# A change to a kernel

A Trainium2 kernel in Tile. Each change is traced through the code before it is run; then its result is given, and at the end why.

## The inputs

The reference program's inputs, by name, type and shape:

~~~text
x: float32 [6250, 256]
src: int32 [100000]
dst: int32 [100000]
edge_attr_64: float32 [100000, 64]
L0_gnn_We: float32 [64, 256]
L0_gnn_be: float32 [256]
L0_gnn_W1: float32 [256, 256]
L0_gnn_b1: float32 [256]
L0_gnn_W2: float32 [256, 256]
L0_gnn_b2: float32 [256]
L0_gnn_gamma: float32 [256]
L0_gnn_beta: float32 [256]
L0_mix_ln1_w: float32 [256]
L0_mix_ln1_b: float32 [256]
L0_mix_Wx: float32 [256, 256]
L0_mix_bx: float32 [256]
L0_mix_Wq: float32 [32, 32]
L0_mix_Wk: float32 [32, 32]
L0_mix_Wv: float32 [32, 32]
L0_mix_Wo: float32 [256, 256]
L0_mix_bo: float32 [256]
L0_mix_ln2_w: float32 [256]
L0_mix_ln2_b: float32 [256]
L0_mix_W1: float32 [1024, 256]
L0_mix_b1: float32 [1024]
L0_mix_W2: float32 [256, 1024]
L0_mix_b2: float32 [256]
L0_ffn_W_gat: float32 [256, 16]
L0_ffn_att_src: float32 [4, 4]
L0_ffn_att_dst: float32 [4, 4]
L0_ffn_b_gat: float32 [16]
L0_ffn_ln_gamma: float32 [16]
L0_ffn_ln_beta: float32 [16]
L0_ffn_W1: float32 [4, 256, 512]
L0_ffn_b1: float32 [4, 512]
L0_ffn_W2: float32 [4, 512, 256]
L0_ffn_b2: float32 [4, 256]
L0_ffn_edge_index: int32 [2, 131072]
~~~

## The kernel

This version passes the check below. Parts that the changes do not touch are left out, as marked.

~~~python
from contextlib import ExitStack
import concourse.bass as bass
import concourse.tile as tile
from concourse import mybir
from concourse.masks import make_identity
from concourse._compat import with_exitstack
F32 = mybir.dt.float32
BF = mybir.dt.bfloat16
I32 = mybir.dt.int32
AF = mybir.ActivationFunctionType
OP = mybir.AluOpType
AX = mybir.AxisListType
PSUM = bass.MemoryType.PSUM
DRAM = bass.MemoryType.DRAM
P = 128
D = 256
KD = D // P
EDIM = 64
MH = 1024
MC = MH // P
NX = 4
XH = 512
XC = XH // P
NH = 4
NC16 = NH * NX
ROW = NC16 + NH
KHI = 64
KEYS = KHI * P
EPS = 1e-5
BIG = 1e30
GW = 4
EG = 8
HALF = EG // 2
AHEAD = 2
HG = 8
KEYBIT = 1 << 29
CW = 64
SURE = 12 * CW * P
@with_exitstack
def gps_layer_kernel(ctx: ExitStack, tc: tile.TileContext, a: dict, out: bass.AP):
    nc = tc.nc
    N = a["x"].shape[0]
    NQ = a["eaQ"].shape[0]
    NE = a["gat_dst"].shape[0]
    NT = (N + P - 1) // P
    NG = (NT + GW - 1) // GW
    NU = NQ * EG
    NUE = a["srcT"].shape[1]
    assert NUE % 2 == 0 and NU - EG < NUE <= NU
    CG = NE // P
    assert NE % P == 0 and NT <= KHI and N <= KEYS
    def rows(t):
        return min(P, N - t * P)
    def group(g):
        t0 = g * GW
        nt = min(GW, NT - t0)
        return t0, nt, min(GW * P, N - t0 * P)
    def parts(t0, nt):
        full = sum(rows(t0 + i) == P for i in range(nt))
        got = [(P, 0, full)] if full else []
        if full < nt:
            got.append((rows(t0 + full), full, 1))
        return got
    const = ctx.enter_context(tc.tile_pool(name="const", bufs=1))
    dram = ctx.enter_context(tc.tile_pool(name="scratch", bufs=1, space=DRAM))
    psum = ExitStack()
    general = [psum.enter_context(tc.tile_pool(name="psum", bufs=5, space=PSUM))]
    pmsg = psum.enter_context(tc.tile_pool(name="pmsg", bufs=1, space=PSUM))
    pwin = psum.enter_context(tc.tile_pool(name="pwin", bufs=1, space=PSUM))
    def bank(name):
        return general[0].tile([P, 512], F32, tag="bank", name=name)
    ident = const.tile([P, P], F32, name="ident")
    make_identity(nc, ident)
    jmp = const.tile([P, P], F32, name="jmp")
    nc.gpsimd.iota(jmp, pattern=[[1, P]], base=0, channel_multiplier=-1, allow_small_or_imprecise_dtypes=True)
    below = const.tile([P, P], F32, name="below")
    nc.vector.tensor_scalar(below, jmp, 0.0, None, op0=OP.is_lt)
    above = const.tile([P, P], F32, name="above")
    nc.vector.tensor_scalar(above, jmp, 0.0, None, op0=OP.is_gt)
    iotaf = const.tile([P, P], F32, name="iotaf")
    nc.gpsimd.iota(iotaf, pattern=[[1, P]], base=0, channel_multiplier=0, allow_small_or_imprecise_dtypes=True)
    iotah = const.tile([P, P], F32, name="iotah")
# ... lines 83 to 86 left out
    pcol = const.tile([P, 1], F32, name="pcol")
    nc.gpsimd.iota(pcol, pattern=[[1, 1]], base=0, channel_multiplier=1, allow_small_or_imprecise_dtypes=True)
    ones = const.tile([P, P], F32, name="ones")
    nc.vector.memset(ones, 1.0)
    eps = const.tile([P, 1], F32, name="eps")
    nc.vector.memset(eps, EPS)
    blocks = const.tile([P, P], F32, name="blocks")
# ... lines 94 to 96 left out
    def load(name, shape, pool=const, eng=None):
        t = pool.tile(shape, a[name].dtype, name="w_" + name)
        src = a[name]
        if len(shape) == 3 and len(src.shape) == 2:
            src = src.rearrange("(k p) n -> p k n", p=P)
        (eng or nc.sync).dma_start(t, src)
        return t
    def load_row(name, n, r=P):
        t = const.tile([r, n], F32, name="r_" + name)
        src = a[name]
        nc.sync.dma_start(t, bass.AP(tensor=src.tensor, offset=src.offset, ap=[[0, r], [1, n]]))
        return t
    def load(name, shape, pool=const, eng=None):
        t = pool.tile(shape, a[name].dtype, name="w_" + name)
        src = a[name]
        if len(shape) == 3 and len(src.shape) == 2:
            src = src.rearrange("(k p) n -> p k n", p=P)
        (eng or nc.scalar).dma_start(t, src)
        return t
    def load_row(name, n, pool=const, col0=0):
        t = pool.tile([P, n], F32, name="r_" + name)
        src = a[name]
        nc.scalar.dma_start(t, bass.AP(tensor=src.tensor, offset=src.offset, ap=[[0, P], [1, n]]))
        return t
    tab_all = const.tile([P, NT, ROW], F32, name="tab_all")
    adst_all = const.tile([P, NT, 8], F32, name="adst_all")
    gate = const.tile([P, NT, NX], F32, name="gate")
    has = const.tile([P, KHI], F32, name="has")
    start_i = const.tile([P, KHI], I32, name="start_i")
    end_i = const.tile([P, KHI], I32, name="end_i")
    live = const.tile([P, 1], I32, name="live")
    hif = const.tile([P, CG], BF, name="hif")
    lof = const.tile([P, CG], BF, name="lof")
    xn_d = dram.tile([N, D], F32, name="xn_d")
    xb_d = dram.tile([N, D], F32, name="xb_d")
    xmT_d = dram.tile([NG, P, KD, GW * P], F32, name="xmT_d")
    x1_d = dram.tile([N, D], F32, name="x1_d")
    xlT_d = dram.tile([NG, P, KD, GW * P], F32, name="xlT_d")
    tab_d = dram.tile([N, ROW], F32, name="tab_d")
    late_d = dram.tile([N + P, D], F32, name="late_d")
    st_d = dram.tile([NE + P, 8], F32, name="st_d")
    srt_d = dram.tile([NE], I32, name="srt_d")
    sum_d = dram.tile([NE, ROW + NH], F32, name="sum_d")
    y_d = dram.tile([NG, P, NX, GW, D], F32, name="y_d")
    def layernorm(pool, src, dst, t0, nt):
        st = pool.tile([P, GW, 6], F32, tag="ln_st", name="ln_st")
        mv = pool.tile([P, GW, 2], F32, tag="ln_mv", name="ln_mv")
        rs = pool.tile([P, GW], F32, tag="ln_rs", name="ln_rs")
# ... lines 145 to 153 left out
    def transpose_group(src, t0, nt, evict):
        for k in range(KD):
            ps = bank("tr")
            for i in range(nt):
                r = rows(t0 + i)
                nc.tensor.transpose(ps[:, i * P:i * P + r], src[:r, i, k * P:(k + 1) * P], ident[:r, :r])
            evict(k, ps)
    def node_rows(ap, t0, r, f, n):
        b = (t0 + f) * P
        return ap[b:b + (n - 1) * P + r, :].rearrange("(t p) d -> p t d", p=r)
    def load_nodes(pool, tag, ap, t0, nt, bufs=None):
        t = pool.tile([P, GW, D], F32, tag=tag, name=tag, bufs=bufs)
        for r, f, n in parts(t0, nt):
            nc.sync.dma_start(t[:r, f:f + n, :], node_rows(ap, t0, r, f, n))
        return t
    res = ctx.enter_context(ExitStack())
    eb = res.enter_context(tc.tile_pool(name="edge_b", bufs=1))
    with tc.tile_pool(name="pa", bufs=4) as pa:
        be = load_row("be", D, eb)
        for g in range(NG):
            t0, nt, cols = group(g)
            xt = load_nodes(pa, "xt", a["x"], t0, nt)
            xn = pa.tile([P, GW, D], F32, tag="xn", name="xn")
# ... lines 177 to 182 left out
    WIN = P // 2
    srcI = eb.tile([P, NUE], I32, name="srcI")
    nc.scalar.dma_start(srcI, a["srcT"])
    we = eb.tile([P, D], F32, name="we")
    for h in range(2):
        nc.scalar.dma_start(we[h * EDIM:(h + 1) * EDIM, :], a["We"])
    rel = eb.tile([P, NU], F32, name="rel")
    early = ExitStack()
    ep = early.enter_context(tc.tile_pool(name="edge_p", bufs=1))
    dstI = ep.tile([P, NUE], I32, name="dstI")
    nc.scalar.dma_start(dstI, a["dstT"])
    base = ep.tile([P, NU], F32, name="base")
    nc.gpsimd.iota(base, pattern=[[WIN, NQ], [0, EG]], base=-WIN, channel_multiplier=0,
                   allow_small_or_imprecise_dtypes=True)
    dstF = ep.tile([P, NU], F32, name="dstF")
# ... lines 198 to 200 left out
    late = ep.tile([P, NU], F32, name="late")
# ... lines 202 to 206 left out
    anyp = ep.tile([P, 1], F32, name="anyp")
    nc.vector.tensor_reduce(anyp, late, AX.X, OP.add)
    with tc.tile_pool(name="zero", bufs=1) as zp:
        ZW = 2048
        zf = zp.tile([P, ZW], F32, name="zf")
# ... lines 212 to 217 left out
    def tile_ok(u):
        return HALF <= u < NUE
    def edge_half(ea, i):
        s, h, j = i // 4, i // 2 % 2, i % 2
        c = (2 * s + j) * P
        return ea[h * EDIM:(h + 1) * EDIM, c:c + P], we[h * EDIM:(h + 1) * EDIM, :]
    def gather_src(xg, u):
        nc.gpsimd.indirect_dma_start(
            out=xg, out_offset=None, in_=xb_d[:, :],
            in_offset=bass.IndirectOffsetOnAxis(ap=srcI[:, u:u + 1], axis=0))
    pa_ = bank("any")
    nc.tensor.matmul(pa_[0:1, 0:1], anyp, ones[:, 0:1], start=True, stop=True)
    anyi = ep.tile([1, 1], I32, name="anyi")
    nc.vector.tensor_copy(anyi, pa_[0:1, 0:1])
    n_late = nc.values_load(anyi[0:1, 0:1], min_val=0, max_val=NU * P)
    with tc.If(n_late > 0):
        with tc.tile_pool(name="late", bufs=2) as lp:
            todump = lp.tile([P, NU], F32, name="todump", bufs=1)
            nc.vector.tensor_scalar(todump, dstF, -1.0, float(N), op0=OP.mult, op1=OP.add)
            nc.vector.tensor_scalar(todump, todump, pcol, None, op0=OP.add)
            for q in range(NQ):
                ea = lp.tile([P, HALF * P], F32, tag="ea", name="ea")
                nc.sync.dma_start(ea, a["eaQ"][q])
                for i in range(EG):
# ... lines 242 to 244 left out
                    xg = lp.tile([P, D], F32, tag="xg", name="xg")
# ... lines 246 to 249 left out
                    m = lp.tile([P, D], F32, tag="m", name="m")
# ... lines 251 to 254 left out
                    S = lp.tile([P, P], F32, tag="S", name="S")
                    nc.vector.tensor_scalar(S, pt[:, :P], dstF[:, u:u + 1], None, op0=OP.is_equal)
                    B = lp.tile([P, P], F32, tag="B", name="B")
                    nc.vector.tensor_tensor(B, S, below, OP.mult)
                    cnt = lp.tile([P, 1], F32, tag="cnt", name="cnt")
# ... lines 260 to 263 left out
                    idx = lp.tile([P, 1], I32, tag="idx", name="idx")
# ... lines 265 to 267 left out
                    ag = lp.tile([P, D], F32, tag="ag", name="ag")
# ... lines 269 to 275 left out
    resid = res.enter_context(tc.tile_pool(name="resid", bufs=1))
# ... lines 277 to 280 left out
    bdq = resid.tile([P, P], F32, name="bdq")
    bdkv = resid.tile([P, 2, P], F32, name="bdkv")
# ... lines 283 to 311 left out
    wmid = resid.tile([P, KD, D], F32, name="wmid")
    kmx = resid.tile([P, KD, NG], F32, name="kmx")
    kmax = resid.tile([P, KD], F32, name="kmax")
    kmr = resid.tile([P, KD, P], F32, name="kmr")
    kva = resid.tile([P, KD, P + 1], F32, name="kva")
    rk = res.enter_context(tc.tile_pool(name="rank_b", bufs=1))
    assert CG == 1024 and NE == P * CG and N <= KEYS == 1 << 13
    keys = [rk.tile([P, CG], F32, name=f"key{i}") for i in range(2)]
    with tc.tile_pool(name="split", bufs=1) as sp:
        si = sp.tile([P, CG], I32, name="si")
        nc.scalar.dma_start(si, a["gat_src"].rearrange("(p c) -> p c", p=P))
        nc.vector.tensor_scalar(si, si, float(N - 1), None, op0=OP.min)
        di = sp.tile([P, CG], I32, name="di")
        nc.scalar.dma_start(di, a["gat_dst"].rearrange("(p c) -> p c", p=P))
        nc.vector.tensor_scalar(di, di, float(KEYS - 1), None, op0=OP.min)
        ti = sp.tile([P, CG], I32, name="ti")
# ... lines 328 to 333 left out
    pi = rk.tile([P, 1], I32, name="pi")
    nc.vector.tensor_copy(pi, pcol)
    bits = rk.tile([P, 7], F32, name="bits")
    for j in range(7):
        bi = rk.tile([P, 1], I32, name=f"bi{j}")
        nc.vector.tensor_scalar(bi, pi, j, 1, op0=OP.logical_shift_right, op1=OP.bitwise_and)
        nc.vector.tensor_copy(bits[:, j:j + 1], bi)
    sg = rk.tile([P, 7], F32, name="sg")
    nc.vector.tensor_scalar(sg, bits, -2.0, 1.0, op0=OP.mult, op1=OP.add)
    nsg = rk.tile([P, 1], F32, name="nsg")
    nc.vector.tensor_scalar(nsg, sg[:, 0:1], -1.0, None, op0=OP.mult)
    turn = rk.tile([P, 7], F32, name="turn")
# ... lines 346 to 348 left out
        def stage(x, y, d):
            xv = x.rearrange("p (b t d) -> p b t d", t=2, d=d)
            yv = y.rearrange("p (b t d) -> p b t d", t=2, d=d)
            nc.vector.tensor_tensor(yv[:, :, 0, :], xv[:, :, 0, :], xv[:, :, 1, :], OP.min)
            nc.vector.tensor_tensor(yv[:, :, 1, :], xv[:, :, 0, :], xv[:, :, 1, :], OP.max)
        def swap(x, y):
            for h in range(2):
                ps = bank("srt")
                for b in range(4):
                    c = (4 * h + b) * P
                    nc.tensor.transpose(ps[:, b * P:(b + 1) * P], x[:, c:c + P], ident)
                nc.scalar.activation(y[:, h * 512:(h + 1) * 512], ps[:, :512], AF.Copy)
# ... lines 361 to 395 left out
    pd = res.enter_context(tc.tile_pool(name="pd", bufs=2))
    zs, hms = {}, {}
    def first_mix(g):
        t0, nt, cols = group(g)
        xn = load_nodes(pd, "xn", xn_d, t0, nt)
        y = pd.tile([P, GW, D], F32, tag="y", name="y")
        layernorm(pd, xn, y, t0, nt)
        yT = pd.tile([P, KD, GW * P], F32, tag="chT", name="yT", bufs=4)
# ... lines 404 to 406 left out
        xm = pd.tile([P, KD, GW * P], F32, tag="xm", name="xm", bufs=2)
# ... lines 408 to 418 left out
    def load_xm(g, cols):
        xm = pd.tile([P, KD, GW * P], F32, tag="xm", name="xm", bufs=2)
        nc.sync.dma_start(xm[:, :, :cols], xmT_d[g, :, :, :cols])
        return xm
    def k_rows():
        nc.vector.tensor_reduce(kmax, kmx, AX.X, OP.max)
        pr = bank("kmr")
        for o in range(KD):
            nc.tensor.matmul(pr[:, o * P:(o + 1) * P], kmax[:, o:o + 1].to_broadcast([P, P]), ident,
                             start=True, stop=True)
        nc.vector.tensor_copy(kmr, pr[:, :KD * P].rearrange("p (k c) -> p k c", k=KD))
        yield 2
    def second_mix(g):
        t0, nt, cols = group(g)
        xm = load_xm(g, cols)
        ek = pd.tile([P, GW, D], F32, tag="y", name="ek").rearrange("p t (k c) -> p t k c", k=KD)
        va = pd.tile([P, GW, KD, P + 1], F32, tag="va", name="va", bufs=1)
# ... lines 436 to 459 left out
    def mid_weights():
        for o in range(KD):
            rd = pd.tile([P, 1], F32, tag="rd", name="rd")
            nc.vector.reciprocal(rd, kva[:, o, P:P + 1])
            kn = pd.tile([P, P], F32, tag="kn", name="kn")
# ... lines 465 to 467 left out
            knT = pd.tile([P, P], F32, tag="knT", name="knT")
# ... lines 469 to 473 left out
    def third_mix(g):
        t0, nt, cols = group(g)
        xm = load_xm(g, cols)
        xn = load_nodes(pd, "xn", xn_d, t0, nt)
        hm = pd.tile([P, GW, D], F32, tag="hm", name="hm")
        hms[g] = hm, xn
        for i in range(nt):
# ... lines 481 to 485 left out
            mx = pd.tile([P, 8], F32, tag="qmx", name="qmx")
            nc.vector.tensor_reduce(mx[:r], pv[:r], AX.X, OP.max)
            q = pd.tile([P, 8, 32], F32, tag="q", name="q", bufs=3)
            nc.vector.tensor_tensor(q[:r], pv[:r], mx[:r].unsqueeze(2).to_broadcast([r, 8, 32]), OP.subtract)
            nc.scalar.activation(q[:r], q[:r], AF.Exp)
            sm = pd.tile([P, 8], F32, tag="qsm", name="qsm")
# ... lines 492 to 498 left out
            qT = pd.tile([P, KD, P], F32, tag="qT", name="qT", bufs=3)
# ... lines 500 to 506 left out
        y = pd.tile([P, GW, D], F32, tag="y", name="y")
        layernorm(pd, hm, y, t0, nt)
        yT = pd.tile([P, KD, GW * P], F32, tag="chT", name="yT", bufs=4)
# ... lines 510 to 512 left out
        hT = pd.tile([P, MC, GW * P], F32, tag="hT", name="hT", bufs=1)
# ... lines 514 to 527 left out
    def graph_mlp(g):
        t0, nt, cols = group(g)
# ... lines 530 to 533 left out
        zT = pd.tile([P, KD, GW * P], F32, tag="chT", name="zT", bufs=4)
        transpose_group(z, t0, nt, lambda k, ps: nc.scalar.activation(zT[:, k, :cols], ps[:, :cols], AF.Copy))
        yield 2 * nt
        h1 = pd.tile([P, KD, GW * P], F32, tag="chT", name="h1", bufs=4)
# ... lines 538 to 562 left out
        y = pd.tile([P, GW, D], F32, tag="y", name="y")
        layernorm(pd, v, y, t0, nt)
        lT = pd.tile([P, KD, GW * P], F32, tag="chT", name="lT", bufs=4)
# ... lines 566 to 576 left out
        for r, f, n in pts:
            s = (slice(0, r), slice(t0 + f, t0 + f + n))
            pr_ = pd.tile([P, GW, NC16], F32, tag="pr", name="pr_")
# ... lines 580 to 603 left out
    WORK = (6 + 2 + 6 + 8 + 2 + 32 + 2 + 4 + 4 + 2 + 1) * NT
    ew = res.enter_context(tc.tile_pool(name="edge_w", bufs=3))
    def sums(g):
        t0, nt, cols = group(g)
        z = load_nodes(ew, "z", xn_d, t0, nt)
        zl = load_nodes(ew, "zl", late_d, t0, nt, bufs=1)
        for r, f, n in parts(t0, nt):
            s = (slice(0, r), slice(f, f + n))
            nc.vector.tensor_add(z[s], z[s], zl[s])
        zs[g] = z
    def add_sums(pw, k, p0, p1):
        if not 0 <= k < NT:
            return
        p1 = min(p1, rows(k))
        if p0 < p1:
            z = zs[k // GW]
            nc.vector.tensor_add(z[p0:p1, k % GW, :], z[p0:p1, k % GW, :], pw[p0:p1, :D])
    def block(q):
        ea = ew.tile([P, HALF * P], F32, tag="ea", name="ea")
        nc.sync.dma_start(ea, a["eaQ"][q])
        S = ew.tile([P, EG, P], F32, tag="S", name="S", bufs=2)
        slots = iotaf if q % 2 else iotah
        nc.vector.tensor_tensor(S, slots.unsqueeze(1).to_broadcast([P, EG, P]),
                                rel[:, q * EG:(q + 1) * EG].unsqueeze(2).to_broadcast([P, EG, P]), OP.is_equal)
        return ea, S
    def gather_four(u):
        xg = ew.tile([P, HALF, D], F32, tag="xg", name="xg", bufs=AHEAD + 1)
        for j in range(HALF):
            if tile_ok(u + j):
                gather_src(xg[:, j, :], u + j)
        return xg
    def block_messages(q, ea, xgs):
        ms = {}
        for s in range(2):
# ... lines 638 to 641 left out
            ps = pmsg.tile([P, HALF, D], F32, tag="msg", name="msg")
# ... lines 643 to 645 left out
            m = ew.tile([P, HALF, D], F32, tag="m", name="m", bufs=3)
# ... lines 647 to 650 left out
    def block_sums(q, S, ms):
        pw = pwin.tile([P, 512], F32, tag="win", name="win")
        todo = [i for i in range(EG) if tile_ok(q * EG + i)]
        for i in todo:
            nc.tensor.matmul(pw[:, :D], S[:, i, :], ms[i // 4][:, i % 4, :],
                             start=i == todo[0], stop=i == todo[-1])
        if q % 2:
            add_sums(pw, q // 2, 0, P)
        else:
            add_sums(pw, q // 2 - 1, P // 2, P)
            add_sums(pw, q // 2, 0, P // 2)
# ... lines 662 to 666 left out
    done, blocked, before = 0, None, None
    for u in heads[:AHEAD]:
        xgs[u] = gather_four(u)
    gathered = min(AHEAD, len(heads))
# ... lines 671 to 685 left out
        before = (q, S, ms) if q < NQ else None
# ... lines 687 to 696 left out
    for _ in sorting:
        pass
    srcS = rk.tile([P, CG], I32, name="srcS")
    nc.vector.tensor_scalar(srcS, keys[0].bitcast(I32), KEYS - 1, None, op0=OP.bitwise_and)
    nc.sync.dma_start(srt_d.rearrange("(p c) -> p c", p=P), srcS)
    firstd = rk.tile([P, 1], I32, name="firstd")
    nc.vector.tensor_scalar(firstd, keys[0].bitcast(I32)[:, 0:1], 13, KEYS - 1,
                            op0=OP.logical_shift_right, op1=OP.bitwise_and)
    nc.vector.tensor_scalar(live, firstd, float(N), None, op0=OP.is_lt)
    res.close()
    psum.close()
    general[0] = ctx.enter_context(tc.tile_pool(name="psum2", bufs=8, space=PSUM))
    ROWM = ROW + NH
    chunks = [(o, CW) for o in range(0, SURE, CW * P)] + [(o, CW // 2) for o in range(SURE, NE, CW // 2 * P)]
    sec = ctx.enter_context(ExitStack())
    pe = sec.enter_context(tc.tile_pool(name="pe", bufs=1))
    pc = sec.enter_context(tc.tile_pool(name="pc", bufs=3))
    srcs = pe.tile([P, CG], I32, name="srcs")
# ... lines 715 to 718 left out
    car = [pe.tile([ROW, 1], F32, name=f"car{i}") for i in range(3)]
    for c, v in zip(car, (0.0, -BIG, 0.0)):
        nc.vector.memset(c, v)
    def gather_rows(o, w):
        G = pc.tile([P, w, ROWM], F32, tag=f"G{w}", name="G", bufs=6 if w == CW else 3)
        for c in range(w):
            nc.gpsimd.indirect_dma_start(
                out=G[:, c, :ROW], out_offset=None, in_=tab_d[:, :],
                in_offset=bass.IndirectOffsetOnAxis(ap=srcs[:, place[o] + c:place[o] + c + 1], axis=0))
        return G
    def carried(T, DD, k, op0, op1, before):
        ps = bank("cT")
        nc.tensor.transpose(ps[:k, :P], T[:, :k], ident)
        nc.tensor.transpose(ps[:k, P:2 * P], DD[:, :k], ident)
        td = pc.tile([ROW, 2 * P], F32, tag="td", name="td")
        nc.vector.tensor_copy(td[:k, :], ps[:k, :2 * P])
        run = pc.tile([ROW, P + 1], F32, tag="run", name="run")
        nc.vector.tensor_copy(run[:k, 0:1], before[:k, :])
        nc.vector.tensor_tensor_scan(run[:k, 1:], td[:k, P:], td[:k, :P], before[:k, :], op0=op0, op1=op1)
        nc.vector.tensor_copy(before[:k, :], run[:k, P:P + 1])
        pb = bank("cB")
        nc.tensor.transpose(pb[:, :k], run[:k, :P], ident[:k, :k])
        cr = pc.tile([P, ROW], F32, tag="cr", name="cr")
        nc.vector.tensor_copy(cr[:, :k], pb[:, :k])
        return cr
    def attend(o, w, G):
        A = pc.tile([P, w, 8], F32, tag=f"A{w}", name="A")
        nc.sync.dma_start(A, st_d[o:o + w * P, :].rearrange("(p w) k -> p w k", p=P))
        def tl(name, *shape):
            return pc.tile([P] + list(shape), F32, tag=f"{name}{w}", name=name, bufs=2)
        keep = tl("keep", w)
        nc.vector.tensor_scalar(keep, A[:, :, NH], -1.0, 1.0, op0=OP.mult, op1=OP.add)
        nb = tl("nb", w)
        nc.vector.tensor_scalar(nb, A[:, :, NH], -BIG, None, op0=OP.mult)
        nf = tl("nf", 1)
        nc.vector.tensor_reduce(nf, keep, AX.X, OP.min)
        nfb = tl("nfb", 1)
        nc.vector.tensor_scalar(nfb, nf, BIG, -BIG, op0=OP.mult, op1=OP.add)
        T = tl("T", ROW)
        DD = tl("DD", ROW)
        S = tl("S", ROW, w)
        for h in range(NH):
            nc.vector.tensor_tensor_scan(S[:, h, :], keep, A[:, :, h], 0.0, op0=OP.mult, op1=OP.add)
        nc.vector.tensor_copy(T[:, :NH], S[:, :NH, w - 1])
        nc.vector.tensor_copy(DD[:, :NH], nf.to_broadcast([P, NH]))
        ca = carried(T, DD, NH, OP.mult, OP.add, car[0])
        for h in range(NH):
            nc.vector.tensor_tensor_scan(S[:, h, :], keep, A[:, :, h], ca[:, h:h + 1], op0=OP.mult, op1=OP.add)
        ee = tl("ee", NH, w)
        nc.vector.tensor_add(ee, G[:, :, NC16:ROW].rearrange("p c h -> p h c"), S[:, :NH, :])
        nc.vector.scalar_tensor_tensor(ee, ee, 0.2, ee, op0=OP.mult, op1=OP.max)
        for h in range(NH):
            nc.vector.tensor_tensor_scan(S[:, h, :], nb, ee[:, h, :], -BIG, op0=OP.add, op1=OP.max)
        T2 = tl("T2", NH)
        nc.vector.tensor_copy(T2, S[:, :NH, w - 1])
        D2 = tl("D2", NH)
        nc.vector.tensor_copy(D2, nfb.to_broadcast([P, NH]))
        cm = carried(T2, D2, NH, OP.add, OP.max, car[1])
        M = tl("M", NH, w + 1)
        nc.vector.tensor_copy(M[:, :, 0], cm[:, :NH])
        for h in range(NH):
            nc.vector.tensor_tensor_scan(M[:, h, 1:], nb, ee[:, h, :], cm[:, h:h + 1], op0=OP.add, op1=OP.max)
        nc.vector.tensor_copy(G[:, :, ROW:].rearrange("p c h -> p h c"), M[:, :, 1:])
        dk = tl("dk", NH, w)
        nc.vector.tensor_sub(dk, M[:, :, :w], M[:, :, 1:])
        dl = tl("dl", NH)
        nc.vector.tensor_sub(dl, M[:, :, 0], M[:, :, w])
        nc.vector.tensor_scalar(dk, dk, 0.0, None, op0=OP.min)
        nc.vector.tensor_scalar(dl, dl, 0.0, None, op0=OP.min)
        nc.scalar.activation(dk, dk, AF.Exp)
        nc.scalar.activation(dl, dl, AF.Exp)
        nc.vector.tensor_tensor(dk, dk, keep.unsqueeze(1).to_broadcast([P, NH, w]), OP.mult)
        nc.vector.tensor_scalar(dl, dl, nf, None, op0=OP.mult)
        nc.vector.tensor_sub(ee, ee, M[:, :, 1:])
        nc.scalar.activation(ee, ee, AF.Exp)
# ... lines 794 to 797 left out
        head = [c // NX for c in range(NC16)] + list(range(NH))
        for c in range(ROW):
            nc.vector.tensor_tensor_scan(S[:, c, :], dk[:, head[c], :], G[:, :, c], 0.0, op0=OP.mult, op1=OP.add)
        nc.vector.tensor_copy(T, S[:, :, w - 1])
        nc.vector.tensor_copy(DD[:, :NC16].rearrange("p (h e) -> p h e", h=NH),
                              dl.unsqueeze(2).to_broadcast([P, NH, NX]))
        nc.vector.tensor_copy(DD[:, NC16:ROW], dl)
        cs = carried(T, DD, ROW, OP.mult, OP.add, car[2])
        for c in range(ROW):
            nc.vector.tensor_tensor_scan(G[:, :, c], dk[:, head[c], :], G[:, :, c], cs[:, c:c + 1],
                                         op0=OP.mult, op1=OP.add)
        nc.sync.dma_start(sum_d[o:o + w * P, :].rearrange("(p w) k -> p w k", p=P), G)
    def places():
        hist = bank("hist")
        iotar = ph.tile([P, P, HG], BF, name="iotar")
        nc.vector.tensor_copy(iotar, iotaf.unsqueeze(2).to_broadcast([P, P, HG]))
        for c0 in range(0, CG, HG):
            lo = phw.tile([P, P, HG], BF, tag="oh_lo", name="oh_lo")
            nc.vector.tensor_tensor(lo, iotar, lof[:, c0:c0 + HG].unsqueeze(1).to_broadcast([P, P, HG]),
                                    OP.is_equal)
            hi = phw.tile([P, KHI, HG], BF, tag="oh_hi", name="oh_hi")
            nc.vector.tensor_tensor(hi, iotar[:, :KHI, :],
                                    hif[:, c0:c0 + HG].unsqueeze(1).to_broadcast([P, KHI, HG]), OP.is_equal)
            for i in range(HG):
                nc.tensor.matmul(hist[:KHI, :P], hi[:, :, i], lo[:, :, i],
                                 start=c0 + i == 0, stop=c0 + i == CG - 1)
        hs = ph.tile([KHI, P], F32, name="hs")
        nc.vector.tensor_copy(hs, hist[:KHI, :P])
        inc = ph.tile([KHI, P], F32, name="inc")
        nc.vector.tensor_tensor_scan(inc, ones[:KHI, :], hs, 0.0, op0=OP.mult, op1=OP.add)
        off = bank("off")
        nc.tensor.matmul(off[:KHI, 0:1], above[:KHI, :KHI], inc[:, P - 1:P], start=True, stop=True)
        offs = ph.tile([KHI, 1], F32, name="offs")
        nc.vector.tensor_copy(offs, off[:KHI, 0:1])
        start = ph.tile([KHI, P], F32, name="start")
        nc.vector.tensor_sub(start, inc, hs)
        nc.vector.tensor_scalar(start, start, offs, None, op0=OP.add)
        tp = bank("tp")
        nc.tensor.transpose(tp[:, :KHI], start, ident[:KHI, :KHI])
        nc.tensor.transpose(tp[:, P:P + KHI], hs, ident[:KHI, :KHI])
        stT = ph.tile([P, KHI], F32, name="stT")
        nc.vector.tensor_copy(stT, tp[:, :KHI])
        degT = ph.tile([P, KHI], F32, name="degT")
        nc.vector.tensor_copy(degT, tp[:, P:P + KHI])
        nc.vector.tensor_scalar(has, degT, 1.0, None, op0=OP.min)
        last = ph.tile([P, KHI], F32, name="last")
        nc.vector.tensor_add(last, stT, degT)
        nc.vector.scalar_tensor_tensor(end_i, last, -1.0, has, op0=OP.add, op1=OP.mult)
        dump = ph.tile([P, 1], F32, name="dump")
        nc.vector.tensor_scalar(dump, pcol, float(NE), None, op0=OP.add)
        gap = ph.tile([P, KHI], F32, name="gap")
        nc.vector.tensor_scalar(gap, stT, dump, None, op0=OP.subtract)
        nc.vector.tensor_mul(gap, gap, has)
        nc.vector.tensor_scalar(start_i, gap, dump, None, op0=OP.add)
    def experts():
        w1s, w2s = [], []
        for e in range(NX):
            w1e = pfw.tile([P, KD, XH], F32, name=f"ew1_{e}")
            nc.sync.dma_start(w1e, a["eW1"][e].rearrange("(k p) n -> p k n", p=P))
            w1s.append(w1e)
            w2e = pfw.tile([P, XC, D], F32, name=f"ew2_{e}")
            nc.sync.dma_start(w2e, a["eW2"][e].rearrange("(k p) n -> p k n", p=P))
            w2s.append(w2e)
        b1 = load("eb1", [P, NX * XC], pfw, nc.sync)
        b2 = pfw.tile([P, NX, D], F32, name="b2")
        nc.sync.dma_start(b2, bass.AP(tensor=a["eb2"].tensor, offset=a["eb2"].offset, ap=[[0, P], [D, NX], [1, D]]))
        for g in range(NG):
            t0, nt, cols = group(g)
            lT = pf.tile([P, KD, GW * P], F32, tag="lT", name="lT")
            nc.sync.dma_start(lT[:, :, :cols], xlT_d[g, :, :, :cols])
            for e in range(NX):
                hT = pf.tile([P, XC, GW * P], F32, tag="hT", name="hT")
                for c in range(XC):
                    ps = bank("e1")
                    for k in range(KD):
                        nc.tensor.matmul(ps[:, :cols], w1s[e][:, k, c * P:(c + 1) * P], lT[:, k, :cols],
                                         start=k == 0, stop=k == KD - 1)
                    nc.scalar.activation(hT[:, c, :cols], ps[:, :cols], AF.Gelu,
                                         bias=b1[:, e * XC + c:e * XC + c + 1])
                yo = pf.tile([P, GW, D], F32, tag="yo", name="yo", bufs=3)
                for i in range(nt):
                    r = rows(t0 + i)
                    ps = bank("e2")
                    for c in range(XC):
                        nc.tensor.matmul(ps[:r, :D], hT[:, c, i * P:i * P + r], w2s[e][:, c, :],
                                         start=c == 0, stop=c == XC - 1)
                    nc.vector.tensor_add(yo[:r, i, :], ps[:r, :D], b2[:r, e, :])
                for r, f, n in parts(t0, nt):
                    nc.sync.dma_start(y_d[g, :r, e, f:f + n, :], yo[:r, f:f + n, :])
                yield
    with tc.tile_pool(name="pfw", bufs=1) as pfw, tc.tile_pool(name="pf", bufs=2) as pf, \
            tc.tile_pool(name="ph", bufs=1) as ph, tc.tile_pool(name="phw", bufs=2) as phw:
        sure = chunks[:SURE // (CW * P)]
        work = experts()
        places_after, scatter_after = 0, 3
        got = {}
        for j, (o, w) in enumerate(sure):
            got[o] = gather_rows(o, w)
            if j == places_after:
                places()
            if j == scatter_after:
                for t in range(NT):
                    r = rows(t)
                    nc.gpsimd.indirect_dma_start(
                        out=st_d[:, :], out_offset=bass.IndirectOffsetOnAxis(ap=start_i[:r, t:t + 1], axis=0),
                        in_=adst_all[:r, t, :], in_offset=None)
            if j >= scatter_after:
                for o2 in [x for x in got if x < o]:
                    attend(o2, w, got.pop(o2))
            for _ in range(-(-NX * NG // len(sure))):
                next(work, None)
        for _ in work:
            pass
        for o2 in list(got):
            attend(o2, CW, got.pop(o2))
    for i, (o, w) in enumerate(chunks[len(sure):]):
        p = o // CG
        n_here = nc.values_load(live[p:p + 1, 0:1], min_val=0, max_val=1)
        with tc.If(n_here > 0):
            attend(o, w, gather_rows(o, w))
    sec.close()
    with tc.tile_pool(name="pg", bufs=1) as pg, tc.tile_pool(name="py", bufs=5) as py:
        ys = {}
        def load_y(g):
            t0, nt, cols = group(g)
            y = py.tile([P, NX, GW, D], F32, tag="y", name="y")
            for r, f, n in parts(t0, nt):
                nc.sync.dma_start(y[:r, :, f:f + n, :], y_d[g, :r, :, f:f + n, :])
            ac = py.tile([P, GW, D], F32, tag="ac", name="ac")
            for r, f, n in parts(t0, nt):
                nc.sync.dma_start(ac[:r, f:f + n, :], node_rows(x1_d, t0, r, f, n))
            ys[g] = y, ac
        gm = pg.tile([P, NT, ROWM], F32, name="gm")
# ... lines 931 to 938 left out
        def tl(name, k):
            return pg.tile([P, NT, k], F32, name=name)
# ... lines 941 to 944 left out
        no = pg.tile([P, NT], F32, name="no")
# ... lines 946 to 968 left out
        def by_row(x, row, op):
            nc.vector.tensor_tensor(x, x, row.unsqueeze(1).to_broadcast([P, NT, NC16]), op)
        def by_node(x, col, op, k):
            nc.vector.tensor_tensor(x, x, col.unsqueeze(2).to_broadcast([P, NT, k]), op)
        nc.vector.tensor_add(sc, sc, s2)
        by_row(sc, b_gat, OP.add)
        mean = pg.tile([P, NT], F32, name="mean")
# ... lines 976 to 979 left out
        var = pg.tile([P, NT], F32, name="var")
        nc.vector.tensor_reduce(var, s2, AX.X, OP.add)
        nc.scalar.activation(var, var, AF.Sqrt, bias=eps, scale=1.0 / NC16)
# ... lines 983 to 992 left out
        bt = pg.tile([P, NT], F32, name="bt")
# ... lines 994 to 1017 left out
def layout(x, src, dst, edge_attr_64, **w):
# ... lines 1019 to 1023 left out
    def cols(v):
        return v.reshape(-1, P).T
    E = np.asarray(dst).size
    NQ = -(-(E + EG // 2 * P) // (EG * P))
    def edges(v, pad):
        full = np.full(((EG // 2 + -(-E // P)) * P,), pad, np.asarray(v).dtype)
        full[EG // 2 * P:EG // 2 * P + E] = np.asarray(v)
        return full.reshape(-1, P).T
# ... lines 1032 to 1035 left out
    got = {
        "x": np.asarray(x), "srcT": edges(src, 0), "dstT": edges(dst, -1), "eaQ": ea,
        "We": gnn["We"], "be": gnn["be"][None], "gW1": gnn["W1"], "gb1": cols(gnn["b1"]),
        "gW2": gnn["W2"], "gb2": gnn["b2"][None], "gamma": gnn["gamma"], "beta": gnn["beta"],
        "ln1_w": cols(mix["ln1_w"]), "ln1_b": cols(mix["ln1_b"]), "WxT": mix["Wx"].T, "bx": cols(mix["bx"]),
        "WqT": mix["Wq"].T, "WkT": mix["Wk"].T, "WvT": mix["Wv"].T, "WoT": mix["Wo"].T, "bo": mix["bo"][None],
# ... lines 1042 to 1049 left out
def program(arrays):
    import concourse.bacc as bacc
    nc = bacc.Bacc("TRN2", target_bir_lowering=False, num_devices=1)
    aps = {k: nc.dram_tensor(f"in_{k}", v.shape, mybir.dt.from_np(v.dtype), kind="ExternalInput").ap()
           for k, v in arrays.items()}
    out = nc.dram_tensor("out", arrays["x"].shape, F32, kind="ExternalOutput").ap()
    with tile.TileContext(nc) as tc:
        gps_layer_kernel(tc, aps, out)
    return nc
def kernel(**inputs):
    from concourse.bass_utils import run_bass_kernel_spmd
    arrays = layout(**inputs)
    nc = program(arrays)
    r = run_bass_kernel_spmd(nc, [{f"in_{k}": v for k, v in arrays.items()}], core_ids=[0])
    return r.results[0]["out"]
~~~

## The check

Each version is built for the chip and then run in the instruction-level simulator with its race detector on. The run must end, and the outputs must be finite and agree with the reference within bounds. A version can fail by a data race, a semaphore race, a deadlock, NaN or inf, wrong values, a read of memory that it has not written, or a refusal by the build. The simulator fills memory that was never written with NaN and refuses most reads of bytes that still belong to an earlier tile. Tile gives a tile its slot at its first write; tiles of one tag take their slots in the order in which the code first writes them, while other ready work may be reordered; a deadlock over slots is found when the kernel is built.

## Change 1, to the kernel above

~~~diff
--- before.py
+++ after.py
@@ -727,6 +727,7 @@
                 in_offset=bass.IndirectOffsetOnAxis(ap=srcs[:, place[o] + c:place[o] + c + 1], axis=0))
         return G
     def carried(T, DD, k, op0, op1, before):
+        yield
         ps = bank("cT")
         nc.tensor.transpose(ps[:k, :P], T[:, :k], ident)
         nc.tensor.transpose(ps[:k, P:2 * P], DD[:, :k], ident)
@@ -736,52 +737,59 @@
         nc.vector.tensor_copy(run[:k, 0:1], before[:k, :])
         nc.vector.tensor_tensor_scan(run[:k, 1:], td[:k, P:], td[:k, :P], before[:k, :], op0=op0, op1=op1)
         nc.vector.tensor_copy(before[:k, :], run[:k, P:P + 1])
+        yield
         pb = bank("cB")
         nc.tensor.transpose(pb[:, :k], run[:k, :P], ident[:k, :k])
         cr = pc.tile([P, ROW], F32, tag="cr", name="cr")
         nc.vector.tensor_copy(cr[:, :k], pb[:, :k])
         return cr
-    def attend(o, w, G):
+    def tl(name, w, *shape):
+        return pc.tile([P] + list(shape), F32, tag=f"{name}{w}", name=name)
+    def prepare(o, w):
         A = pc.tile([P, w, 8], F32, tag=f"A{w}", name="A")
         nc.sync.dma_start(A, st_d[o:o + w * P, :].rearrange("(p w) k -> p w k", p=P))
-        def tl(name, *shape):
-            return pc.tile([P] + list(shape), F32, tag=f"{name}{w}", name=name, bufs=2)
-        keep = tl("keep", w)
+        keep = tl("keep", w, w)
         nc.vector.tensor_scalar(keep, A[:, :, NH], -1.0, 1.0, op0=OP.mult, op1=OP.add)
-        nb = tl("nb", w)
+        nb = tl("nb", w, w)
         nc.vector.tensor_scalar(nb, A[:, :, NH], -BIG, None, op0=OP.mult)
-        nf = tl("nf", 1)
+        nf = tl("nf", w, 1)
         nc.vector.tensor_reduce(nf, keep, AX.X, OP.min)
-        nfb = tl("nfb", 1)
+        ad = tl("ad", w, NH, w)
+        for h in range(NH):
+            nc.vector.tensor_tensor_scan(ad[:, h, :], keep, A[:, :, h], 0.0, op0=OP.mult, op1=OP.add)
+        T = tl("T1", w, NH)
+        nc.vector.tensor_copy(T, ad[:, :, w - 1])
+        DD = tl("D1", w, NH)
+        nc.vector.tensor_copy(DD, nf.to_broadcast([P, NH]))
+        ca = yield from carried(T, DD, NH, OP.mult, OP.add, car[0])
+        for h in range(NH):
+            nc.vector.tensor_tensor_scan(ad[:, h, :], keep, A[:, :, h], ca[:, h:h + 1], op0=OP.mult, op1=OP.add)
+        ready[o] = keep, nb, nf, ad
+    def attend(o, w, G):
+        keep, nb, nf, ad = ready.pop(o)
+        nfb = tl("nfb", w, 1)
         nc.vector.tensor_scalar(nfb, nf, BIG, -BIG, op0=OP.mult, op1=OP.add)
-        T = tl("T", ROW)
-        DD = tl("DD", ROW)
-        S = tl("S", ROW, w)
-        for h in range(NH):
-            nc.vector.tensor_tensor_scan(S[:, h, :], keep, A[:, :, h], 0.0, op0=OP.mult, op1=OP.add)
-        nc.vector.tensor_copy(T[:, :NH], S[:, :NH, w - 1])
-        nc.vector.tensor_copy(DD[:, :NH], nf.to_broadcast([P, NH]))
-        ca = carried(T, DD, NH, OP.mult, OP.add, car[0])
-        for h in range(NH):
-            nc.vector.tensor_tensor_scan(S[:, h, :], keep, A[:, :, h], ca[:, h:h + 1], op0=OP.mult, op1=OP.add)
-        ee = tl("ee", NH, w)
-        nc.vector.tensor_add(ee, G[:, :, NC16:ROW].rearrange("p c h -> p h c"), S[:, :NH, :])
+        T = tl("T", w, ROW)
+        DD = tl("DD", w, ROW)
+        S = tl("S", w, ROW, w)
+        ee = tl("ee", w, NH, w)
+        nc.vector.tensor_add(ee, G[:, :, NC16:ROW].rearrange("p c h -> p h c"), ad)
         nc.vector.scalar_tensor_tensor(ee, ee, 0.2, ee, op0=OP.mult, op1=OP.max)
         for h in range(NH):
             nc.vector.tensor_tensor_scan(S[:, h, :], nb, ee[:, h, :], -BIG, op0=OP.add, op1=OP.max)
-        T2 = tl("T2", NH)
+        T2 = tl("T2", w, NH)
         nc.vector.tensor_copy(T2, S[:, :NH, w - 1])
-        D2 = tl("D2", NH)
+        D2 = tl("D2", w, NH)
         nc.vector.tensor_copy(D2, nfb.to_broadcast([P, NH]))
-        cm = carried(T2, D2, NH, OP.add, OP.max, car[1])
-        M = tl("M", NH, w + 1)
+        cm = yield from carried(T2, D2, NH, OP.add, OP.max, car[1])
+        M = tl("M", w, NH, w + 1)
         nc.vector.tensor_copy(M[:, :, 0], cm[:, :NH])
         for h in range(NH):
             nc.vector.tensor_tensor_scan(M[:, h, 1:], nb, ee[:, h, :], cm[:, h:h + 1], op0=OP.add, op1=OP.max)
         nc.vector.tensor_copy(G[:, :, ROW:].rearrange("p c h -> p h c"), M[:, :, 1:])
-        dk = tl("dk", NH, w)
+        dk = tl("dk", w, NH, w)
         nc.vector.tensor_sub(dk, M[:, :, :w], M[:, :, 1:])
-        dl = tl("dl", NH)
+        dl = tl("dl", w, NH)
         nc.vector.tensor_sub(dl, M[:, :, 0], M[:, :, w])
         nc.vector.tensor_scalar(dk, dk, 0.0, None, op0=OP.min)
         nc.vector.tensor_scalar(dl, dl, 0.0, None, op0=OP.min)
@@ -802,27 +810,38 @@
         nc.vector.tensor_copy(DD[:, :NC16].rearrange("p (h e) -> p h e", h=NH),
                               dl.unsqueeze(2).to_broadcast([P, NH, NX]))
         nc.vector.tensor_copy(DD[:, NC16:ROW], dl)
-        cs = carried(T, DD, ROW, OP.mult, OP.add, car[2])
+        cs = yield from carried(T, DD, ROW, OP.mult, OP.add, car[2])
         for c in range(ROW):
             nc.vector.tensor_tensor_scan(G[:, :, c], dk[:, head[c], :], G[:, :, c], cs[:, c:c + 1],
                                          op0=OP.mult, op1=OP.add)
         nc.sync.dma_start(sum_d[o:o + w * P, :].rearrange("(p w) k -> p w k", p=P), G)
+    ready = {}
     def places():
         hist = bank("hist")
+        half = CG // 2
         iotar = ph.tile([P, P, HG], BF, name="iotar")
         nc.vector.tensor_copy(iotar, iotaf.unsqueeze(2).to_broadcast([P, P, HG]))
-        for c0 in range(0, CG, HG):
+        for c0 in range(0, half, HG // 2):
+            cs = [c0, half + c0]
             lo = phw.tile([P, P, HG], BF, tag="oh_lo", name="oh_lo")
-            nc.vector.tensor_tensor(lo, iotar, lof[:, c0:c0 + HG].unsqueeze(1).to_broadcast([P, P, HG]),
-                                    OP.is_equal)
             hi = phw.tile([P, KHI, HG], BF, tag="oh_hi", name="oh_hi")
-            nc.vector.tensor_tensor(hi, iotar[:, :KHI, :],
-                                    hif[:, c0:c0 + HG].unsqueeze(1).to_broadcast([P, KHI, HG]), OP.is_equal)
-            for i in range(HG):
-                nc.tensor.matmul(hist[:KHI, :P], hi[:, :, i], lo[:, :, i],
-                                 start=c0 + i == 0, stop=c0 + i == CG - 1)
+            pair = lambda f: f.rearrange("p (b c) -> p b c", b=2)[:, :, c0:c0 + HG // 2]
+            for oh, f, n in ((lo, lof, P), (hi, hif, KHI)):
+                nc.vector.tensor_tensor(
+                    oh.rearrange("p k (b c) -> p k b c", b=2), iotar[:, :n].rearrange("p k (b c) -> p k b c", b=2),
+                    pair(f).unsqueeze(1).to_broadcast([P, n, 2, HG // 2]), OP.is_equal)
+            for i in range(HG // 2):
+                for b in range(2):
+                    nc.tensor.matmul(hist[b * KHI:(b + 1) * KHI, :P], hi[:, :, b * HG // 2 + i],
+                                     lo[:, :, b * HG // 2 + i], start=c0 + i == 0, stop=c0 + i == half - 1)
+        both = ph.tile([P, P], F32, name="both")
+        nc.vector.tensor_copy(both, hist[:, :P])
+        fold = ph.tile([P, KHI], F32, name="fold")
+        nc.vector.tensor_add(fold, ident[:, :KHI], ident[:, KHI:])
+        ph_ = bank("hsum")
+        nc.tensor.matmul(ph_[:KHI, :P], fold, both, start=True, stop=True)
         hs = ph.tile([KHI, P], F32, name="hs")
-        nc.vector.tensor_copy(hs, hist[:KHI, :P])
+        nc.vector.tensor_copy(hs, ph_[:KHI, :P])
         inc = ph.tile([KHI, P], F32, name="inc")
         nc.vector.tensor_tensor_scan(inc, ones[:KHI, :], hs, 0.0, op0=OP.mult, op1=OP.add)
         off = bank("off")
@@ -861,60 +880,93 @@
         b1 = load("eb1", [P, NX * XC], pfw, nc.sync)
         b2 = pfw.tile([P, NX, D], F32, name="b2")
         nc.sync.dma_start(b2, bass.AP(tensor=a["eb2"].tensor, offset=a["eb2"].offset, ap=[[0, P], [D, NX], [1, D]]))
+        def first(g, e, lT):
+            t0, nt, cols = group(g)
+            hT = pf.tile([P, XC, GW * P], F32, tag="hT", name="hT")
+            for c in range(XC):
+                ps = bank("e1")
+                for k in range(KD):
+                    nc.tensor.matmul(ps[:, :cols], w1s[e][:, k, c * P:(c + 1) * P], lT[:, k, :cols],
+                                     start=k == 0, stop=k == KD - 1)
+                nc.scalar.activation(hT[:, c, :cols], ps[:, :cols], AF.Gelu,
+                                     bias=b1[:, e * XC + c:e * XC + c + 1])
+            return hT
+        def second(g, e, hT):
+            t0, nt, cols = group(g)
+            yo = pf.tile([P, GW, D], F32, tag="yo", name="yo", bufs=3)
+            for i in range(nt):
+                r = rows(t0 + i)
+                ps = bank("e2")
+                for c in range(XC):
+                    nc.tensor.matmul(ps[:r, :D], hT[:, c, i * P:i * P + r], w2s[e][:, c, :],
+                                     start=c == 0, stop=c == XC - 1)
+                nc.vector.tensor_add(yo[:r, i, :], ps[:r, :D], b2[:r, e, :])
+            for r, f, n in parts(t0, nt):
+                nc.sync.dma_start(y_d[g, :r, e, f:f + n, :], yo[:r, f:f + n, :])
+        last = None
         for g in range(NG):
-            t0, nt, cols = group(g)
             lT = pf.tile([P, KD, GW * P], F32, tag="lT", name="lT")
-            nc.sync.dma_start(lT[:, :, :cols], xlT_d[g, :, :, :cols])
+            nc.sync.dma_start(lT[:, :, :group(g)[2]], xlT_d[g, :, :, :group(g)[2]])
             for e in range(NX):
-                hT = pf.tile([P, XC, GW * P], F32, tag="hT", name="hT")
-                for c in range(XC):
-                    ps = bank("e1")
-                    for k in range(KD):
-                        nc.tensor.matmul(ps[:, :cols], w1s[e][:, k, c * P:(c + 1) * P], lT[:, k, :cols],
-                                         start=k == 0, stop=k == KD - 1)
-                    nc.scalar.activation(hT[:, c, :cols], ps[:, :cols], AF.Gelu,
-                                         bias=b1[:, e * XC + c:e * XC + c + 1])
-                yo = pf.tile([P, GW, D], F32, tag="yo", name="yo", bufs=3)
-                for i in range(nt):
-                    r = rows(t0 + i)
-                    ps = bank("e2")
-                    for c in range(XC):
-                        nc.tensor.matmul(ps[:r, :D], hT[:, c, i * P:i * P + r], w2s[e][:, c, :],
-                                         start=c == 0, stop=c == XC - 1)
-                    nc.vector.tensor_add(yo[:r, i, :], ps[:r, :D], b2[:r, e, :])
-                for r, f, n in parts(t0, nt):
-                    nc.sync.dma_start(y_d[g, :r, e, f:f + n, :], yo[:r, f:f + n, :])
+                now = g, e, first(g, e, lT)
                 yield
+                if last is not None:
+                    second(*last)
+                yield
+                last = now
+        second(*last)
+        yield
+    def scatter_starts():
+        for t in range(NT):
+            r = rows(t)
+            nc.gpsimd.indirect_dma_start(
+                out=st_d[:, :], out_offset=bass.IndirectOffsetOnAxis(ap=start_i[:r, t:t + 1], axis=0),
+                in_=adst_all[:r, t, :], in_offset=None)
     with tc.tile_pool(name="pfw", bufs=1) as pfw, tc.tile_pool(name="pf", bufs=2) as pf, \
-            tc.tile_pool(name="ph", bufs=1) as ph, tc.tile_pool(name="phw", bufs=2) as phw:
+            tc.tile_pool(name="ph", bufs=1) as ph, tc.tile_pool(name="phw", bufs=2) as phw, \
+            tc.manual_schedule(engines={mybir.EngineType.PE, mybir.EngineType.DVE, mybir.EngineType.Activation,
+                                mybir.EngineType.Pool}):
         sure = chunks[:SURE // (CW * P)]
         work = experts()
-        places_after, scatter_after = 0, 3
-        got = {}
-        for j, (o, w) in enumerate(sure):
-            got[o] = gather_rows(o, w)
-            if j == places_after:
-                places()
-            if j == scatter_after:
-                for t in range(NT):
-                    r = rows(t)
-                    nc.gpsimd.indirect_dma_start(
-                        out=st_d[:, :], out_offset=bass.IndirectOffsetOnAxis(ap=start_i[:r, t:t + 1], axis=0),
-                        in_=adst_all[:r, t, :], in_offset=None)
-            if j >= scatter_after:
-                for o2 in [x for x in got if x < o]:
-                    attend(o2, w, got.pop(o2))
-            for _ in range(-(-NX * NG // len(sure))):
-                next(work, None)
-        for _ in work:
-            pass
-        for o2 in list(got):
-            attend(o2, CW, got.pop(o2))
+        AFTER, GBUFS = 3, 6
+        rows_of = {o: gather_rows(o, w) for o, w in sure[:AFTER]}
+        places()
+        scatter_starts()
+        rows_of.update((o, gather_rows(o, w)) for o, w in sure[AFTER:GBUFS])
+        gathered = GBUFS
+        FIRST, EACH = 24, 8.6
+        due = [FIRST + 2 if j < AFTER else FIRST + 10 + EACH * (j - AFTER) for j in range(len(sure))]
+        prepared, attended, active, finished, turn = 0, 0, [], 0, 0
+        preparing = None
+        while True:
+            more = next(work, True) is None
+            turn += 1
+            if not more and attended == len(sure) and not active:
+                break
+            if preparing is None and prepared < len(sure) and turn >= FIRST:
+                preparing = prepare(*sure[prepared])
+            if preparing is not None and next(preparing, True) is True:
+                preparing = None
+                prepared += 1
+            before = len(active)
+            active = [x for x in active if next(x, True) is None]
+            finished += before - len(active)
+            if attended < prepared and len(active) < 2 and (turn >= due[attended] or not more):
+                o, w = sure[attended]
+                active.append(attend(o, w, rows_of.pop(o)))
+                attended += 1
+            while gathered < min(finished + GBUFS, len(sure)):
+                rows_of[sure[gathered][0]] = gather_rows(*sure[gathered])
+                gathered += 1
     for i, (o, w) in enumerate(chunks[len(sure):]):
         p = o // CG
         n_here = nc.values_load(live[p:p + 1, 0:1], min_val=0, max_val=1)
         with tc.If(n_here > 0):
-            attend(o, w, gather_rows(o, w))
+            G = gather_rows(o, w)
+            for _ in prepare(o, w):
+                pass
+            for _ in attend(o, w, G):
+                pass
     sec.close()
     with tc.tile_pool(name="pg", bufs=1) as pg, tc.tile_pool(name="py", bufs=5) as py:
         ys = {}
~~~

### Trace

1. Hunks in order.
   - `carried` becomes a generator with two yields. It uses PSUM tag `bank` (8 slots) and tiles `td`, `run`, `cr`, `car`.
   - `tl` moves out of `attend`, takes `w`, and drops `bufs=2`, so its tags take the `bufs=3` of `pc`.
   - `prepare` is split from `attend`. It writes `A`, `keep`, `nb`, `nf`, `ad`, `T1`, `D1`, and hands four of them over in `ready[o]`.
   - `attend` becomes a generator that reads those four.
   - `places` builds two 64-row histograms in one bank and folds them with a matmul.
   - `experts` is split into `first` and `second`, with `hT` carried one step.
   - `scatter_starts` is a function called right after `places()`.
   - The sure-chunk loop runs under `tc.manual_schedule` for PE, DVE, Activation and Pool, paced by `turn`, `due`, `FIRST` and `EACH`.
   - The conditional tail drains both generators.

2. `hist` groups. Does `start` for b=1 clear the bits of b=0? The outputs are `hist[b * KHI:(b + 1) * KHI, :P]`, partitions 0-63 and 64-127. The Trainium skill's PSUM page limits the clear to the bank times the quadrants written, so quadrants 0-1 and 2-3 stay independent. For c0=0, i=0 both halves start. The middle trips accumulate. At c0=508, i=3, `c0 + i == half - 1` is 511 and both stop. Columns 0-511 and 512-1023 are each visited once.

3. Histogram operands. `pair(f)` is [P,2,4], broadcast to [P,n,2,4], and the output view is also [P,n,2,4]: three free dimensions, which fits three 3-D patterns. `fold[p,j]` is 1 for p=j and p=j+64, so `matmul(ph_[:KHI, :P], fold, both)` gives 64 rows holding the sum of both halves. `both` reads all 128 written partitions.

4. `experts`. `hT` has two slots. The order is first0, first1, second0, first2. first2 takes the slot of hT0, whose last reader in second0 is already issued. At the end `second(*last)` drains the final one. The order holds.

5. `bank`. Every `ps` and `pb` inside `carried` is written and read between two yields, so no bank is held across a suspension. `car[i]` is stepped in chunk order: prepares run one at a time, and attends advance in list order with the older one ahead.

6. `scatter_starts`. It writes `st_d` before any `prepare` loads `A` from it. Tile tracks that DRAM tile, and the call precedes turn 24 in program order. `start_i` comes from `places()` immediately before. `G` has six buffers; three gathers and then three more fill them, and later ones require `gathered < finished + GBUFS`. That count is bounded by finished attends.

7. Space. For w=64 the `tl` tiles sum to 256+256+4+1024+16+16+4+80+80+5120+1024+16+16+1040+1024+16 = 9992 bytes, times 3 = 29976. For w=32 they sum to 5128, times 3 = 15384. The rest of `pc` is G 36864+9216, A 6144+3072, td 3072, run 1548, cr 240, so `pc` totals 105516. `pe` shows 4108, `pfw` 36928, `pf` 36864, `ph` 5384, `phw` 6144, which makes 194944. `const` shows 8972 + 128·NT. With NT=49, for example, the total is 210188, plus slot padding. The SBUF page gives about 208 KiB, or 212992 bytes. Some tiles in the omitted lines are unknown, so this is tight, and the printed lines do not establish an overflow.

8. Slots of `keep`, `nb` and `nf` across generators. These have three slots per tag. They are first written in the first step of `prepare` and last read in `attend`. Where is the last read? `attend` has four yields, so five steps. Step 1 pops `ready` and reads `ad`. Step 3 runs from `pb` of the `car[1]` call: it uses `nb` for `M[:, h, 1:]`, then `dk` times `keep.unsqueeze(1)`, then `dl` times `nf`. So `keep` of a chunk is freed only after step 3 of its attend. Lines 794-797 inside `attend` are left out and can only lengthen that life.

9. Does anything bound `prepare`? The guard is `preparing is None and prepared < len(sure) and turn >= FIRST`. It mentions neither `attended` nor `finished`. Each prepare takes three steps, so prepare j starts at turn 24+3j and finishes at 26+3j.

10. First trips. Attends are appended at the end of a turn and step from the next.
    - Attend 0: appended 26, step 3 at 29, ends 31.
    - Attend 1: appended 29, step 3 at 32, ends 34.
    - Attend 2: appended 32, step 3 at 35, ends 37.
    - Prepare 3 starts at 33 and takes slot 0: free after 29.
    - Prepare 4 at 36 needs attend 1 past 32: free.
    - Prepare 5 at 39 needs attend 2 past 35: free.

11. Middle trips. `due[3]` is 34; prepare 3 finishes at 35, so attend 3 is appended at 35 and its step 3 is at 38. Prepare 6 starts at 42 and reuses that slot: free. `due[4]` is 42.6, so attend 4 is appended at 43 although prepare 4 ended at 38. Its steps fall on 44, 45, 46, and `keep` of chunk 4 is last read at 46. Prepare 7 starts at 24+21 = 45.

12. At turn 45 `keep` of chunks 4, 5 and 6 hold all three slots. Prepare 7's `nc.vector.tensor_scalar(keep, ...)` is a fourth live tile. It is written on DVE before step 2 of attend 4, because within a turn the prepare step precedes the active step. Its release needs the `tensor_tensor(dk, dk, keep...)` of attend 4, emitted on DVE one turn later.

13. Could reordering rescue it? DVE is among the engines named in `manual_schedule`, so on its plain meaning DVE keeps the written order, and the queue is FIFO. The write waits for a release whose last reader is behind it on the same engine: a cycle. The Trainium skill does not say how `manual_schedule` works.

14. Could attend 4 start earlier? Only through `not more`, that is, if `experts` ends before turn 43. It yields 2·NX·NG+1 = 8·NG+1 times, so that needs NG ≤ 5, or N ≤ 2560. Window sizing advances 64 nodes per 1024 edges and the printed `dst` holds 100000 edges, which points to N in the thousands beyond that. `EACH` pacing to turn 102.8 also matches NG near 13. The gap then widens: prepares step by 3 turns, attends by 8.6.

15. Forecast. The histogram, experts, scatter and tail close. The space total is a lesser risk of refusal. The fault met first should be the three-slot hand-off between `prepare` and `attend`: prepare 7 blocks on chunk 4's `keep`, whose last DVE reader sits behind it. The build should report a slot deadlock.

Verdict before the run: it deadlocks (chance of passing: 8 in 100).

### Result

The version deadlocked.

~~~text
DeadlockException: Deadlock detected!
Tile lT_40765 (needed by I-40766, InstDMACopy from kernel.py::909) is waiting for a slot of tag 'lT' (without tag= or offset=, a tile's tag is its name) of pool 'pf' (bufs=2); all of that tag's slots are held by lT_39851, lT_40421.
Tile A_40619 (needed by I-40620, InstDMACopy from kernel.py::750) is waiting for a slot of tag 'A64' of pool 'pc' (bufs=3); all of that tag's slots are held by A_40014, A_40186, A_40500.
Tile keep_40016 (needed by I-40017, InstTensorScalarPtr from kernel.py::752) is waiting for a slot of tag 'keep64' of pool 'pc' (bufs=3); all of that tag's slots are held by keep_39177, keep_39574, keep_39906.
Tile G_40228 (needed by I-40231, InstDMACopy from kernel.py::725) is waiting for a slot of tag 'G64' of pool 'pc' (bufs=6); all of that tag's slots are held by G_37193, G_37386, G_38472, G_38880, G_39277, G_39658.
If the tiles on a line above must be live at the same time, raise bufs= for their tag or give some of them another tag.
  line 1114, in kernel: nc = program(arrays)
  line 1108, in program: with tile.TileContext(nc) as tc:
~~~

## Trying a fix

Steps 9 to 13 found this. `keep_40016`, waiting on `keep64` (bufs=3), is chunk 7's. `A64` and `G64` queue behind it, and `lT` follows. A repair can count finished attends before a prepare starts; more slots would only postpone the drift.

~~~diff
--- before.py
+++ after.py
@@ -944,5 +944,5 @@
             if not more and attended == len(sure) and not active:
                 break
-            if preparing is None and prepared < len(sure) and turn >= FIRST:
+            if preparing is None and prepared < min(finished + 3, len(sure)) and turn >= FIRST:
                 preparing = prepare(*sure[prepared])
             if preparing is not None and next(preparing, True) is True:
~~~

Prepare j now starts only after attend j-3 has issued every step, so the readers of `A`, `keep`, `nb`, `nf` and `ad` of that chunk precede the new writes on DVE. The loop still ends: with no attend active, up to three chunks may be prepared ahead. `run` is held by at most two attends and one prepare, its three slots. No space is added; the unknown total and faults the deadlock hid remain the risks. Chance of passing: 85 in 100.

The patched version passed the check.

The run confirms that the bound on `finished` ends the deadlock; the patched version was not run on a chip. It cures the fault and gives up how far `prepare` runs ahead. The bound is stricter than needed: prepare 7 waits until turn 49, though step 3 at 46 reads `keep` last.

"more slots would only postpone the drift" is false here. For the 12 sure chunks six slots for each of the tags of `keep`, `nb`, `nf` and `ad` would suffice by the turn arithmetic: prepare 11 starts at 57, chunk 5's step 3 is at 55. No run tested that, nor whether the added slots fit in the space.

## Why change 1 failed

A slot is free only after its tile's last use, read or write, and that use must not stand behind the first write that needs the slot on an engine kept in written order. The rule comes from the message and the code.

Before the change one `attend` call issued the write of `keep` and its last read before the next call began, so the written order never put a new write ahead of an old read. Splitting off `prepare` and starting it with no regard to how far `attend` had come removed that.

On a chip. The build stops while the instructions are being ordered, so no program exists and nothing reaches a chip.

The trace in hindsight. The forecast was right. Steps 8 to 12 decided it, and they hold.

Step 8 reads past left-out lines inside `attend`, which could only lengthen the life. Step 13 took the plain meaning of `manual_schedule`, which the result supports. Step 14 guessed at the size of N; the deadlock fits an attend 4 that did not start early enough to free its slot. Step 7 left the space total open: the patched version keeps every tile size and slot count of the failing one and passed, so the space sufficed.

To carry over. When a change splits a routine into a producer and a consumer that run at different paces on an engine kept in written order, count how many handed-over tiles are live at each first write of the producer, and compare that with the `bufs` of their tag. Something must keep that count within `bufs`: the producer's start test, or the pacing over a fixed number of chunks.
